# A change to a kernel

A Trainium2 kernel in Tile for eight cores. Each change is traced through the code before it is run; then its result is given, and at the end why.

## The inputs

From the reference program:

~~~python
kernel_name = 'mk_cond_resid_d4_seqx_r4_cccbc9'
~~~

The reference program's inputs, by name, type and shape, before any split over the cores:

~~~text
x: bfloat16 [4, 512, 512]
fside_BxSx1_0: bfloat16 [4, 512, 1]
cond_2048: bfloat16 [4, 512]
L1_cond_W_emb: bfloat16 [512, 1024]
L1_cond_b_emb: bfloat16 [1024]
L1_cond_g_norm: bfloat16 [512]
L1_cond_W_qkv: bfloat16 [512, 1536]
L1_cond_g_q: bfloat16 [32]
L1_cond_g_k: bfloat16 [32]
L1_cond_W_out: bfloat16 [512, 512]
L2_cond_W_ih: bfloat16 [512, 1536]
L2_cond_W_hh: bfloat16 [512, 1536]
L2_cond_b_ih: bfloat16 [1536]
L2_cond_b_hh: bfloat16 [1536]
~~~

## The kernel

This version passes the check below. Lines that stand in the diff are not repeated here, as marked.

~~~python
import math
from concourse import mybir
import concourse.bass as bass
BF = mybir.dt.bfloat16
F = mybir.dt.float32
A = mybir.AluOpType
AF = mybir.ActivationFunctionType
AX = mybir.AxisListType
PSUM = bass.MemoryType.PSUM
K = 5120.0
N_IT = 7
def input_shard_spec():
    return {
        "x": (("core_a", "core_b"), None, None),
        "fside_BxSx1_0": (("core_a", "core_b"), None, None),
        "cond_2048": (("core_a", "core_b"), None),
    }
def bc(ap, n):
    return ap.unsqueeze(2).broadcast_to([ap.shape[0], ap.shape[1], n])
def kernel(tc, ins, outs):
    nc = tc.nc
    out = outs[0]
    v, s, g, t_, sy = nc.vector, nc.scalar, nc.gpsimd, nc.tensor, nc.sync
    pid_v = v.partition_id()
    pid_t = t_.partition_id()
    pid_g = g.partition_id()
# ... lines 27 to 47 stand in the diff
        sy.dma_start(out=wqkv[:], in_=ins["L1_cond_W_qkv"].rearrange("(k p) n -> p k n", p=128))
        wout = P.tile([128, 4, 512], BF, name="wout")
        sy.dma_start(out=wout[:], in_=ins["L1_cond_W_out"].rearrange("(k p) n -> p k n", p=128))
        wih = P.tile([128, 4, 1536], BF, name="wih")
# ... lines 52 to 57 stand in the diff
        ident = P.tile([128, 128], BF, name="ident")
        g.tensor_copy(out=ident[:], in_=identF[:])
        onesF = P.tile([128, 128], F, name="onesF")
        g.memset(onesF[:], 1.0)
        ones32 = P.tile([128, 32], BF, name="ones32")
        g.memset(ones32[:], 1.0)
        blk = P.tile([128, 4, 32], BF, name="blk")
        g.memset(blk[:], 1.0)
        g.affine_select(out=blk[:], in_=blk[:], compare_op=A.is_ge, fill=0.0, base=0, pattern=[[-32, 4], [0, 32]], channel_multiplier=1)
        g.affine_select(out=blk[:], in_=blk[:], compare_op=A.is_ge, fill=0.0, base=31, pattern=[[32, 4], [0, 32]], channel_multiplier=-1)
        blkf = blk[:].rearrange("p a b -> p (a b)")
        iota = P.tile([128, 512], F, name="iota")
        g.iota(iota[:], pattern=[[1, 512]], base=0, channel_multiplier=0, allow_small_or_imprecise_dtypes=True)
        iop = P.tile([128, 4], F, name="iop")
        g.iota(iop[:], pattern=[[128, 4]], base=0, channel_multiplier=1, allow_small_or_imprecise_dtypes=True)
        sel = P.tile([128, 2], F, name="sel")
        g.iota(sel[:], pattern=[[1, 2]], base=0, channel_multiplier=0, allow_small_or_imprecise_dtypes=True)
        hsel = P.tile([128, 1], F, name="hsel")
        v.tensor_copy(out=hsel[:], in_=sel[:, bass.ds(h_v, 1)])
        eps6 = P.tile([128, 1], F, name="eps6")
        g.memset(eps6[:], 1e-6)
# ... lines 79 to 120 stand in the diff
            c0 = 4.72 / 512.0 ** 3
            base = sc[:, 0:1]
            v.scalar_tensor_tensor(out=base, in0=ab2[:, 0:1], scalar=c0, in1=ab2[:, 1:2], op0=A.mult, op1=A.mult)
            mult1 = P.tile([128, 3], F, name="mult1")
            for i, m in enumerate((0.7, 1.0, 1.43)):
                g.memset(mult1[:, i:i + 1], m)
            mult2 = P.tile([128, 3], F, name="mult2")
            for i, m in enumerate((0.98, 1.0, 1.02)):
                g.memset(mult2[:, i:i + 1], m)
            def count(T, nT, cnt):
                v.tensor_scalar(out=junk[:], in0=B[:], scalar1=T[:, 0:1], scalar2=0.0, op0=A.is_gt, op1=A.add, accum_out=cnt[:, 0:1])
                v.tensor_scalar(out=junk[:], in0=B[:], scalar1=T[:, 1:2], scalar2=0.0, op0=A.is_gt, op1=A.add, accum_out=cnt[:, 1:2])
                s.activation(E[:].rearrange("p a b -> p (a b)"), B[:], AF.Sign, bias=nT[:, 2:3], accum_out=cnt[:, 2:3])
# ... lines 134 to 140 stand in the diff
                ti = T[:].bitcast(I32)
                v.tensor_scalar(out=ti, in0=ti, scalar1=-65536, scalar2=32768, op0=A.bitwise_and, op1=A.bitwise_or)
                v.tensor_scalar(out=nT[:], in0=T[:], scalar1=-1.0, scalar2=None, op0=A.mult)
            T1 = P.tile([128, 3], F, name="T1")
# ... lines 145 to 169 stand in the diff
            T2 = P.tile([128, 3], F, name="T2")
# ... lines 171 to 214 stand in the diff
                for k in range(4):
                    t_.matmul(pe[:, m:m + 1], lhsT=wemb[:, k, m * 128:(m + 1) * 128], rhs=condb[:, k:k + 1], start=(k == 0), stop=(k == 3), skip_group_check=True)
            em = P.tile([128, 8], F, name="em")
            v.tensor_tensor(out=em[:], in0=pe[:], in1=vT[:, 8:16], op=A.add)
            v.scalar_tensor_tensor(out=G[:], in0=em[:, 0:4], scalar=1.0, in1=vT[:, 16:20], op0=A.add, op1=A.mult)
# ... lines 220 to 226 stand in the diff
            s.activation(rst[:], rst[:], AF.Exp, scale=-0.5)
            for r in range(4):
                v.tensor_scalar(out=xr[:, r], in0=x0[:, r], scalar1=rst[:, r:r + 1], scalar2=None, op0=A.mult)
            for k in range(4):
                pt = Q.tile([128, 512], BF, name="pt")
# ... lines 232 to 381 stand in the diff
            i0i = P.tile([128, 512], mybir.dt.int32, name="i0i")
            w1 = P.tile([128, 512], F, name="w1")
# ... lines 384 to 413 stand in the diff
~~~

## The check

Each version is built for the chip and then run in the instruction-level simulator with its race detector on. The run must end, and the outputs must be finite and agree with the reference within bounds. A version can fail by a data race, a semaphore race, a deadlock, NaN or inf, wrong values, a read of memory that it has not written, or a refusal by the build. The simulator fills memory that was never written with NaN and refuses most reads of bytes that still belong to an earlier tile. Tile gives a tile its slot at its first write; tiles of one tag take their slots in the order in which the code first writes them, while other ready work may be reordered; a deadlock over slots is found when the kernel is built. The race detector takes semaphore waits and drains, with what follows from them, as order. Queue order serves between TensorE's matmuls and transposes, except in the row-tile case below; on another engine it does not order a compute instruction's write after an earlier compute instruction's read, whatever the distance. It also counts as data races, when nothing orders them, two engines on one PSUM bank and 32-partition quadrant, reads included; two matmuls from different row tiles of one tiling mode into one bank and quadrant; and two Pool instructions in which different Q7 cores both read or both write the same 16 partitions, the cores being counted from each operand's start partition. A wait on an engine's compute instruction covers its earlier compute instructions. Most reads of SBUF or PSUM bytes last written under another tensor's name are refused, padding included.

## Change 1, to the kernel above

~~~diff
--- before.py
+++ after.py
@@ -27,21 +27,23 @@
     h_v = pid_v % 2
     h_t = pid_t % 2
     h_g = pid_g % 2
-    with tc.tile_pool(name="w", bufs=1) as P, tc.tile_pool(name="rot", bufs=3) as R:
+    with tc.tile_pool(name="w", bufs=1) as P:
         xs = P.tile([128, 4, 512], BF, name="xs")
-        sy.dma_start(out=xs[:], in_=ins["x"][0].rearrange("(k p) n -> p k n", p=128))
+        xv = ins["x"][0].rearrange("(k p) n -> p k n", p=128)
         vec = P.tile([48, 128], BF, name="vec")
-        s.dma_start(out=vec[0:4, :], in_=ins["cond_2048"].rearrange("o (k p) -> (o k) p", p=128))
-        s.dma_start(out=vec[4:8, :], in_=ins["fside_BxSx1_0"].rearrange("o (k p) u -> (o k) (p u)", p=128))
         tb = P.tile([128, 512], BF, name="tb")
+        fsb = P.tile([128, 4], BF, name="fsb")
+        sy.dma_start(out=xs[:, 0:2], in_=xv[:, 0:2])
+        s.dma_start(out=xs[:, 2:4], in_=xv[:, 2:4])
+        sy.dma_start(out=fsb[:], in_=ins["fside_BxSx1_0"].rearrange("o (k p) u -> p (o k u)", p=128))
         s.dma_start(out=tb[:], in_=ins["cond_2048"][0].partition_broadcast(128))
-        g.dma_start(out=vec[8:16, :], in_=ins["L1_cond_b_emb"].rearrange("(k p) -> k p", p=128))
-        g.dma_start(out=vec[16:20, :], in_=ins["L1_cond_g_norm"].rearrange("(k p) -> k p", p=128))
-        g.dma_start(out=vec[20:32, :], in_=ins["L2_cond_b_ih"].rearrange("(k p) -> k p", p=128))
-        g.dma_start(out=vec[32:44, :], in_=ins["L2_cond_b_hh"].rearrange("(k p) -> k p", p=128))
-        for j in range(4):
-            g.dma_start(out=vec[44:45, 32 * j:32 * j + 32], in_=ins["L1_cond_g_q"][:].unsqueeze(0))
-            g.dma_start(out=vec[45:46, 32 * j:32 * j + 32], in_=ins["L1_cond_g_k"][:].unsqueeze(0))
+        sy.dma_start(out=vec[0:4, :], in_=ins["cond_2048"].rearrange("o (k p) -> (o k) p", p=128))
+        s.dma_start(out=vec[8:16, :], in_=ins["L1_cond_b_emb"].rearrange("(k p) -> k p", p=128))
+        sy.dma_start(out=vec[16:20, :], in_=ins["L1_cond_g_norm"].rearrange("(k p) -> k p", p=128))
+        s.dma_start(out=vec[20:32, :], in_=ins["L2_cond_b_ih"].rearrange("(k p) -> k p", p=128))
+        sy.dma_start(out=vec[32:44, :], in_=ins["L2_cond_b_hh"].rearrange("(k p) -> k p", p=128))
+        s.dma_start(out=vec[44:45, :].rearrange("o (j d) -> o j d", j=4), in_=ins["L1_cond_g_q"][:].unsqueeze(0).unsqueeze(0).broadcast_to([1, 4, 32]))
+        sy.dma_start(out=vec[45:46, :].rearrange("o (j d) -> o j d", j=4), in_=ins["L1_cond_g_k"][:].unsqueeze(0).unsqueeze(0).broadcast_to([1, 4, 32]))
         wemb = P.tile([128, 4, 1024], BF, name="wemb")
         sy.dma_start(out=wemb[:], in_=ins["L1_cond_W_emb"].rearrange("(k p) n -> p k n", p=128))
         wqkv = P.tile([128, 4, 1536], BF, name="wqkv")
@@ -52,6 +54,7 @@
         sy.dma_start(out=wih[:], in_=ins["L2_cond_W_ih"].rearrange("(k p) n -> p k n", p=128))
         whh = P.tile([128, 4, 1536], BF, name="whh")
         sy.dma_start(out=whh[:], in_=ins["L2_cond_W_hh"].rearrange("(k p) n -> p k n", p=128))
+        s.preload_act_table_set("natural_log_exp_and_others")
         identF = P.tile([128, 128], F, name="identF")
         g.memset(identF[:], 0.0)
         g.affine_select(out=identF[:], in_=identF[:], compare_op=A.not_equal, fill=1.0, base=0, pattern=[[-1, 128]], channel_multiplier=1)
@@ -79,42 +82,46 @@
         vT = P.tile([128, 48], F, name="vT")
         condb = P.tile([128, 4], BF, name="condb")
         sc = P.tile([128, 64], F, name="sc")
-        adj = P.tile([128, 4, 512], F, name="adj")
-        B = P.tile([128, 2048], BF, name="B")
-        junk = P.tile([128, 2048], BF, name="junk")
         x0 = P.tile([128, 4, 512], BF, name="x0")
         x0own = P.tile([128, 2, 512], BF, name="x0own")
         G = P.tile([128, 4], F, name="G")
         SH = P.tile([128, 4], F, name="SH")
         xnT = P.tile([128, 4, 512], BF, name="xnT")
-        adjf = adj[:].rearrange("p a b -> p (a b)")
-        with tc.tile_pool(name="ps0", bufs=2, space=PSUM) as Q, tc.tile_pool(name="ps1", bufs=1, space=PSUM) as Q1:
+        LPc = tc.tile_pool(name="l0", bufs=1)
+        with tc.tile_pool(name="ps0", bufs=2, space=PSUM) as Q, tc.tile_pool(name="ps1", bufs=1, space=PSUM) as Q1, LPc as LP:
+            adj = LP.tile([128, 4, 512], F, name="adj")
+            B = LP.tile([128, 2048], BF, name="B")
+            junk = LP.tile([128, 2048], BF, name="junk")
+            adjf = adj[:].rearrange("p a b -> p (a b)")
+            mx = P.tile([128, 4], F, name="mx")
+            es = P.tile([128, 4], F, name="es")
+            E = LP.tile([128, 4, 512], F, name="E")
+            t1 = LP.tile([128, 4, 256], BF, name="t1")
+            t2 = LP.tile([128, 4, 128], BF, name="t2")
+            for hh in range(2):
+                r2 = slice(2 * hh, 2 * hh + 2)
+                v.tensor_tensor(out=t1[:, r2], in0=xs[:, r2, 0:256], in1=xs[:, r2, 256:512], op=A.max)
+                v.tensor_tensor(out=t2[:, r2], in0=t1[:, r2, 0:128], in1=t1[:, r2, 128:256], op=A.max)
+                v.reduce_max(out=mx[:, r2], in_=t2[:, r2], axis=AX.X)
+                v.tensor_scalar(out=mx[:, r2], in0=mx[:, r2], scalar1=-1.0, scalar2=None, op0=A.mult)
+            rs = P.tile([128, 4], F, name="rs")
+            for r in range(4):
+                r1 = slice(r, r + 1)
+                s.activation(E[:, r], xs[:, r], AF.Exp, bias=mx[:, r1], accum_out=es[:, r1])
+                v.reciprocal(out=rs[:, r1], in_=es[:, r1])
+                v.tensor_tensor(out=rs[:, r1], in0=rs[:, r1], in1=fsb[:, r1], op=A.mult)
+                v.scalar_tensor_tensor(out=adj[:, r], in0=E[:, r], scalar=rs[:, r1], in1=tb[:], op0=A.mult, op1=A.mult)
+                d = adj[:, r, r * 128:(r + 1) * 128]
+                g.affine_select(out=d, in_=d, compare_op=A.not_equal, fill=-3e38, base=0, pattern=[[-1, 128]], channel_multiplier=1)
+                s.copy(B[:, r * 512:(r + 1) * 512], adj[:, r])
             pv = Q1.tile([128, 48], BF, name="pv")
             t_.transpose(pv[:, 0:46], vec[0:46, :], ident[0:46, 0:46])
             v.tensor_copy(out=vT[:, 0:46], in_=pv[:, 0:46])
             v.tensor_copy(out=condb[:], in_=pv[:, 0:4])
-            condT, sT = vT[:, 0:4], vT[:, 4:8]
-            mx = P.tile([128, 4], F, name="mx")
-            es = P.tile([128, 4], F, name="es")
-            E = P.tile([128, 4, 512], F, name="E")
-            for r in range(4):
-                v.reduce_max(out=mx[:, r:r + 1], in_=xs[:, r], axis=AX.X)
-            v.tensor_scalar(out=mx[:], in0=mx[:], scalar1=-1.0, scalar2=None, op0=A.mult)
-            for r in range(4):
-                s.activation(E[:, r], xs[:, r], AF.Exp, bias=mx[:, r:r + 1], accum_out=es[:, r:r + 1])
-            rs = P.tile([128, 4], F, name="rs")
-            v.reciprocal(out=rs[:], in_=es[:])
-            v.tensor_tensor(out=rs[:], in0=rs[:], in1=sT, op=A.mult)
-            dneg = P.tile([128, 4, 128], F, name="dneg")
-            for r in range(4):
-                v.scalar_tensor_tensor(out=adj[:, r], in0=E[:, r], scalar=rs[:, r:r + 1], in1=tb[:], op0=A.mult, op1=A.mult)
-                d = adj[:, r, r * 128:(r + 1) * 128]
-                g.affine_select(out=d, in_=d, compare_op=A.not_equal, fill=-3e38, base=0, pattern=[[-1, 128]], channel_multiplier=1)
-            s.copy(B[:], adjf)
             ab = P.tile([128, 8], F, name="ab")
-            s.activation(ab[:], vT[:, 0:8], AF.Abs)
             ab2 = P.tile([128, 2], F, name="ab2")
-            v.reduce_sum(out=ab2[:], in_=ab[:].rearrange("p (a b) -> p a b", a=2), axis=AX.X)
+            s.activation(ab[:, 0:4], fsb[:], AF.Abs, accum_out=ab2[:, 0:1])
+            s.activation(ab[:, 4:8], vT[:, 0:4], AF.Abs, accum_out=ab2[:, 1:2])
             pb = Q.tile([128, 32], F, name="pc")
             t_.matmul(pb[:, 0:2], lhsT=onesF[:], rhs=ab2[:], start=True, stop=True)
             v.tensor_copy(out=ab2[:], in_=pb[:, 0:2])
@@ -134,7 +141,7 @@
                 v.tensor_scalar(out=cnt[:, 2:3], in0=cnt[:, 2:3], scalar1=0.5, scalar2=1024.0, op0=A.mult, op1=A.add)
                 pc = Q.tile([128, 32], F, name="pc")
                 t_.matmul(pc[:, 0:3], lhsT=onesF[:], rhs=cnt[:, 0:3], start=True, stop=True)
-                v.tensor_copy(out=cnt[:, 4:7], in_=pc[:, 0:3])
+                return pc[:, 0:3]
             I32 = mybir.dt.int32
             def mkT(T, nT, m, ref):
                 v.tensor_scalar(out=T[:], in0=m[:], scalar1=ref, scalar2=None, op0=A.mult)
@@ -145,25 +152,22 @@
             nT1 = P.tile([128, 3], F, name="nT1")
             c1 = P.tile([128, 8], F, name="c1")
             mkT(T1, nT1, mult1, base)
-            count(T1, nT1, c1)
-            N1 = c1[:, 4:7]
-            u1 = P.tile([128, 3], F, name="u1")
-            v.tensor_scalar(out=u1[:], in0=N1, scalar1=1.0, scalar2=None, op0=A.max)
-            v.reciprocal(out=u1[:], in_=u1[:])
-            gg = sc[:, 1:2]
-            v.tensor_scalar(out=gg, in0=N1[:, 1:2], scalar1=K, scalar2=None, op0=A.is_ge)
             dT = P.tile([128, 2, 2], F, name="dT")
             qT = P.tile([128, 2, 2], F, name="qT")
             v.tensor_tensor(out=dT[:, 0], in0=T1[:, 1:3], in1=T1[:, 0:2], op=A.subtract)
+            N1 = count(T1, nT1, c1)
+            u1 = P.tile([128, 3], F, name="u1")
+            gg = sc[:, 1:2]
+            v.reciprocal(out=u1[:], in_=N1)
+            v.tensor_scalar(out=gg, in0=N1[:, 1:2], scalar1=K, scalar2=None, op0=A.is_ge)
             v.tensor_tensor(out=dT[:, 1], in0=u1[:, 1:3], in1=u1[:, 0:2], op=A.subtract)
             v.scalar_tensor_tensor(out=qT[:, 0], in0=dT[:, 0], scalar=gg, in1=T1[:, 0:2], op0=A.mult, op1=A.add)
             v.scalar_tensor_tensor(out=qT[:, 1], in0=dT[:, 1], scalar=gg, in1=u1[:, 0:2], op0=A.mult, op1=A.add)
             w2 = P.tile([128, 2], F, name="w2")
             v.tensor_tensor(out=w2[:], in0=qT[:, :, 1], in1=qT[:, :, 0], op=A.subtract)
             a2 = P.tile([128, 4], F, name="a2")
-            v.tensor_scalar(out=a2[:, 0:1], in0=w2[:, 1:2], scalar1=1e-9, scalar2=None, op0=A.max)
-            v.reciprocal(out=a2[:, 1:2], in_=a2[:, 0:1])
             v.tensor_scalar(out=a2[:, 2:3], in0=qT[:, 1, 0:1], scalar1=-1.0, scalar2=1.0 / K, op0=A.mult, op1=A.add)
+            v.reciprocal(out=a2[:, 1:2], in_=w2[:, 1:2])
             v.tensor_tensor(out=a2[:, 2:3], in0=a2[:, 2:3], in1=a2[:, 1:2], op=A.mult)
             est = sc[:, 2:3]
             v.scalar_tensor_tensor(out=est, in0=a2[:, 2:3], scalar=w2[:, 0:1], in1=qT[:, 0, 0:1], op0=A.mult, op1=A.add)
@@ -171,44 +175,51 @@
             nT2 = P.tile([128, 3], F, name="nT2")
             c2 = P.tile([128, 8], F, name="c2")
             mkT(T2, nT2, mult2, est)
-            count(T2, nT2, c2)
-            N2 = c2[:, 4:7]
-            g2 = sc[:, 3:4]
-            v.tensor_scalar(out=g2, in0=N2[:, 1:2], scalar1=K, scalar2=None, op0=A.is_ge)
             dd = P.tile([128, 2, 2], F, name="dd")
             qq = P.tile([128, 2, 2], F, name="qq")
             v.tensor_tensor(out=dd[:, 0], in0=T2[:, 1:3], in1=T2[:, 0:2], op=A.subtract)
-            v.tensor_tensor(out=dd[:, 1], in0=N2[:, 1:3], in1=N2[:, 0:2], op=A.subtract)
+            N2 = count(T2, nT2, c2)
+            g2 = sc[:, 3:4]
+            v.tensor_scalar(out=g2, in0=N2[:, 1:2], scalar1=K, scalar2=None, op0=A.is_ge)
             v.scalar_tensor_tensor(out=qq[:, 0], in0=dd[:, 0], scalar=g2, in1=T2[:, 0:2], op0=A.mult, op1=A.add)
-            v.scalar_tensor_tensor(out=qq[:, 1], in0=dd[:, 1], scalar=g2, in1=N2[:, 0:2], op0=A.mult, op1=A.add)
-            lo, hi, Nhi = sc[:, 4:5], qq[:, 0, 1:2], qq[:, 1, 1:2]
-            kk = sc[:, 5:6]
-            v.tensor_copy(out=lo, in_=qq[:, 0, 0:1])
-            v.tensor_scalar(out=kk, in0=Nhi, scalar1=-1.0, scalar2=K, op0=A.mult, op1=A.add)
-            wd = sc[:, 6:7]
-            v.tensor_tensor(out=wd, in0=hi, in1=lo, op=A.subtract)
-            v.tensor_scalar(out=wd, in0=wd, scalar1=1.0 / 32, scalar2=None, op0=A.mult)
-            Vc = P.tile([128, 2048], F, name="Vc")
+            N2s = P.tile([128, 3], F, name="N2s")
+            v.tensor_copy(out=N2s[:], in_=N2)
+            hi = qq[:, 0, 1:2]
+            Vc = LP.tile([128, 2048], F, name="Vc")
             c16 = P.tile([128, 16], F, name="c16")
             for hh in range(2):
                 sl = slice(hh * 1024, hh * 1024 + 1024)
                 v.scalar_tensor_tensor(out=Vc[:, sl], in0=adjf[:, sl], scalar=hi, in1=adjf[:, sl], op0=A.is_le, op1=A.mult)
                 v.max(out=c16[:, hh * 8:hh * 8 + 8], in_=Vc[:, sl])
+            v.tensor_tensor(out=dd[:, 1], in0=N2s[:, 1:3], in1=N2s[:, 0:2], op=A.subtract)
+            v.scalar_tensor_tensor(out=qq[:, 1], in0=dd[:, 1], scalar=g2, in1=N2s[:, 0:2], op0=A.mult, op1=A.add)
+            Nhi = qq[:, 1, 1:2]
+            los = [P.tile([128, 1], F, name=f"lo{i}") for i in range(4)]
+            lom = [P.tile([128, 1], F, name=f"lom{i}") for i in range(3)]
+            wds = [P.tile([128, 1], F, name=f"wd{i}") for i in range(3)]
+            wfull = P.tile([128, 1], F, name="wfull")
+            kk = sc[:, 5:6]
+            v.tensor_copy(out=los[0][:], in_=qq[:, 0, 0:1])
+            v.tensor_tensor(out=wfull[:], in0=hi, in1=los[0][:], op=A.subtract)
+            for i in range(3):
+                v.tensor_scalar(out=wds[i][:], in0=wfull[:], scalar1=32.0 ** -(i + 1), scalar2=None, op0=A.mult)
+            v.tensor_scalar(out=kk, in0=Nhi, scalar1=-1.0, scalar2=K, op0=A.mult, op1=A.add)
             th = P.tile([128, 32], F, name="th")
             cm = P.tile([128, 32, 16], BF, name="cm")
             cn = P.tile([128, 32], F, name="cn")
-            mm = sc[:, 7:8]
+            mm = P.tile([128, 1], F, name="mm")
             for rnd in range(3):
-                v.tensor_scalar(out=th[:], in0=iota[:, 0:32], scalar1=wd, scalar2=lo, op0=A.mult, op1=A.add)
+                v.tensor_scalar(out=th[:], in0=iota[:, 0:32], scalar1=wds[rnd][:], scalar2=los[rnd][:], op0=A.mult, op1=A.add)
                 v.tensor_tensor(out=cm[:], in0=c16[:].unsqueeze(1).broadcast_to([128, 32, 16]), in1=bc(th[:], 16), op=A.is_gt)
                 v.reduce_sum(out=cn[:], in_=cm[:], axis=AX.X)
+                v.tensor_tensor(out=lom[rnd][:], in0=los[rnd][:], in1=wds[rnd][:], op=A.subtract)
                 pc = Q.tile([128, 32], F, name="pc")
                 t_.matmul(pc[:], lhsT=onesF[:], rhs=cn[:], start=True, stop=True)
-                v.tensor_scalar(out=cn[:], in0=pc[:], scalar1=kk, scalar2=0.0, op0=A.is_ge, op1=A.add, accum_out=mm)
-                v.tensor_scalar(out=mm, in0=mm, scalar1=-1.0, scalar2=None, op0=A.add)
-                v.scalar_tensor_tensor(out=lo, in0=mm, scalar=wd, in1=lo, op0=A.mult, op1=A.add)
-                v.tensor_scalar(out=wd, in0=wd, scalar1=1.0 / 32, scalar2=None, op0=A.mult)
-            v.scalar_tensor_tensor(out=x0[:].rearrange("p a b -> p (a b)"), in0=adjf, scalar=lo, in1=xs[:].rearrange("p a b -> p (a b)"), op0=A.is_gt, op1=A.add)
+                v.tensor_scalar(out=cn[:], in0=pc[:], scalar1=kk, scalar2=0.0, op0=A.is_ge, op1=A.add, accum_out=mm[:])
+                v.scalar_tensor_tensor(out=los[rnd + 1][:], in0=mm[:], scalar=wds[rnd][:], in1=lom[rnd][:], op0=A.mult, op1=A.add)
+            lo = los[3][:]
+            for r in range(4):
+                v.scalar_tensor_tensor(out=x0[:, r], in0=adj[:, r], scalar=lo, in1=xs[:, r], op0=A.is_gt, op1=A.add)
             g.tensor_copy(out=x0own[:], in_=x0[:, bass.ds(h_g * 2, 2), :])
             pe = Q1.tile([128, 8], F, name="pe")
             for m in range(8):
@@ -220,7 +231,7 @@
             v.tensor_copy(out=SH[:], in_=em[:, 4:8])
             ssq = P.tile([128, 4], F, name="ssq")
             rst = P.tile([128, 4], F, name="rst")
-            xr = P.tile([128, 4, 512], BF, name="xr")
+            xr = LP.tile([128, 4, 512], BF, name="xr")
             for r in range(4):
                 s.activation(junk[:, 0:512], x0[:, r], AF.Square, accum_out=ssq[:, r:r + 1])
             s.activation(rst[:], ssq[:], AF.Ln, scale=1.0 / 512, bias=eps6[:])
@@ -232,150 +243,7 @@
                 for r in range(4):
                     t_.transpose(pt[:, r * 128:(r + 1) * 128], xr[:, r, k * 128:(k + 1) * 128], ident[:])
                 v.tensor_scalar(out=xnT[:, k], in0=pt[:], scalar1=G[:, k:k + 1], scalar2=SH[:, k:k + 1], op0=A.mult, op1=A.add)
-        QT = P.tile([128, 4, 256], BF, name="QT")
-        KT = P.tile([128, 4, 512], BF, name="KT")
-        V = P.tile([128, 4, 512], BF, name="V")
-        with tc.tile_pool(name="psq", bufs=2, space=PSUM) as Q:
-            for m in range(8):
-                isq = m < 4
-                n = 256 if isq else 512
-                pq = Q.tile([128, 512], F, name="pq")
-                for k in range(4):
-                    rhs = xnT[:, k, bass.ds(h_t * 256, 256)] if isq else xnT[:, k, :]
-                    t_.matmul(pq[:, 0:n], lhsT=wqkv[:, k, m * 128:(m + 1) * 128], rhs=rhs, start=(k == 0), stop=(k == 3))
-                sq = R.tile([128, 512], BF, name="sq")
-                s.activation(sq[:, 0:n], pq[:, 0:n], AF.Square)
-                pss = Q.tile([128, 512], F, name="pss")
-                t_.matmul(pss[:, 0:n], lhsT=blkf, rhs=sq[:, 0:n], start=True, stop=True)
-                rq = R.tile([128, 512], F, name="rq")
-                s.activation(rq[:, 0:n], pss[:, 0:n], AF.Ln, scale=1.0 / 32, bias=eps6[:])
-                s.activation(rq[:, 0:n], rq[:, 0:n], AF.Exp, scale=-0.5)
-                gsc = vT[:, 44:45] if isq else vT[:, 45:46]
-                dst = QT[:, m, :] if isq else KT[:, m - 4, :]
-                v.scalar_tensor_tensor(out=dst, in0=pq[:, 0:n], scalar=gsc, in1=rq[:, 0:n], op0=A.mult, op1=A.mult)
-            for r in range(4):
-                pq = Q.tile([128, 512], F, name="pq")
-                for k in range(4):
-                    t_.matmul(pq[:], lhsT=xnT[:, k, r * 128:(r + 1) * 128], rhs=wqkv[:, k, 1024:1536], start=(k == 0), stop=(k == 3))
-                v.tensor_copy(out=V[:, r], in_=pq[:])
-        oT = P.tile([128, 4, 256], BF, name="oT")
-        with tc.tile_pool(name="pss", bufs=3, space=PSUM) as Q, tc.tile_pool(name="pso", bufs=1, space=PSUM) as Q1:
-            for m in range(4):
-                po = Q1.tile([128, 256], F, name="po")
-                pd = Q1.tile([128, 256], F, name="pd")
-                for jp in range(2):
-                    for kp in range(2):
-                        psc = Q.tile([128, 2, 2, 256], F, name="psc")
-                        for j2 in range(2):
-                            j = jp * 2 + j2
-                            pr = slice(32 * j, 32 * j + 32)
-                            for k2 in range(2):
-                                kt = kp * 2 + k2
-                                t_.matmul(psc[:, j2, k2, :], lhsT=KT[pr, m, kt * 128:(kt + 1) * 128], rhs=QT[pr, m, :], start=True, stop=True)
-                        pT = R.tile([128, 2, 2, 256], BF, name="pT")
-                        s.activation(pT[:], psc[:], AF.Exp, scale=32.0 ** -0.5)
-                        for j2 in range(2):
-                            j = jp * 2 + j2
-                            h = 4 * m + j
-                            pr = slice(32 * j, 32 * j + 32)
-                            for k2 in range(2):
-                                kt = kp * 2 + k2
-                                t_.matmul(po[pr, :], lhsT=V[:, kt, h * 32:(h + 1) * 32], rhs=pT[:, j2, k2, :], start=(kt == 0), stop=(kt == 3), skip_group_check=True)
-                                t_.matmul(pd[pr, :], lhsT=ones32[:], rhs=pT[:, j2, k2, :], start=(kt == 0), stop=(kt == 3), skip_group_check=True)
-                rd = R.tile([128, 256], F, name="rd")
-                v.reciprocal(out=rd[:], in_=pd[:])
-                v.tensor_tensor(out=oT[:, m], in0=po[:], in1=rd[:], op=A.mult)
-        x1T = P.tile([128, 4, 256], F, name="x1T")
-        x1b = P.tile([128, 4, 256], BF, name="x1b")
-        girz = P.tile([128, 4, 2, 256], BF, name="girz")
-        gin = P.tile([128, 4, 256], BF, name="gin")
-        bi = P.tile([128, 12], F, name="bi")
-        v.tensor_tensor(out=bi[:, 0:8], in0=vT[:, 20:28], in1=vT[:, 32:40], op=A.add)
-        v.tensor_copy(out=bi[:, 8:12], in_=vT[:, 28:32])
-        bhn = vT[:, 40:44]
-        with tc.tile_pool(name="psx", bufs=2, space=PSUM) as Q:
-            for m in range(4):
-                px = Q.tile([128, 256], F, name="px")
-                for k in range(4):
-                    t_.matmul(px[:], lhsT=wout[:, k, m * 128:(m + 1) * 128], rhs=oT[:, k], start=(k == 0), stop=False, skip_group_check=True)
-                t_.matmul(px[:], lhsT=ident[:], rhs=oT[:, m], start=False, stop=False, skip_group_check=True)
-                for i in range(2):
-                    t_.matmul(px[:, i * 128:(i + 1) * 128], lhsT=x0own[:, i, m * 128:(m + 1) * 128], rhs=ident[:], start=False, stop=(i == 1), skip_group_check=True)
-                s.copy(x1T[:, m], px[:])
-                v.tensor_copy(out=x1b[:, m], in_=px[:])
-            for m in range(12):
-                px = Q.tile([128, 256], F, name="px")
-                for k in range(4):
-                    t_.matmul(px[:], lhsT=wih[:, k, m * 128:(m + 1) * 128], rhs=x1b[:, k], start=(k == 0), stop=(k == 3))
-                if m < 4:
-                    dst = girz[:, m, 0, :]
-                elif m < 8:
-                    dst = girz[:, m - 4, 1, :]
-                else:
-                    dst = gin[:, m - 8, :]
-                if m % 2:
-                    s.activation(dst, px[:], AF.Identity, bias=bi[:, m:m + 1])
-                else:
-                    v.tensor_scalar(out=dst, in0=px[:], scalar1=bi[:, m:m + 1], scalar2=None, op0=A.add)
-        h0e = P.tile([128, 4], F, name="h0e")
-        hc = P.tile([128, 1], F, name="hc")
-        v.tensor_scalar(out=hc[:], in0=hsel[:], scalar1=-1.0, scalar2=1.0, op0=A.mult, op1=A.add)
-        v.tensor_scalar(out=h0e[:], in0=vT[:, 0:4], scalar1=hc[:], scalar2=None, op0=A.mult)
-        every = [P.tile([128, 8, 4], F, name=f"ev{i}") for i in range(N_IT)]
-        mine = [P.tile([128, 4], F, name=f"mine{i}") for i in range(N_IT)]
-        gat = P.tile([128, 8, 1024], BF, name="gat")
-        res = P.tile([128, 1024], BF, name="res")
-        inits = []
-        H = [[P.tile([128, 260], BF, name=f"H{a}{f}") for f in range(4)] for a in range(2)]
-        with tc.tile_pool(name="psg", bufs=1, space=PSUM) as Q, tc.collective(
-            replica_groups=[list(range(8))], shared_outs=[e[:] for e in every[:N_IT - 2]] + [gat[:]], sems=N_IT - 1) as cc:
-            prz = [Q.tile([128, 2, 256], F, name=f"prz{f}") for f in range(4)]
-            pn = [Q.tile([128, 256], F, name=f"pn{f}") for f in range(4)]
-            for it in range(N_IT):
-                if it < 2:
-                    init = h0e
-                else:
-                    init = P.tile([128, 4], F, name=f"init{it}")
-                    cc.wait_inc(cc.sems[it - 2], incs[it - 2], acquire=[every[it - 2][:]])
-                    ev = every[it - 2][:, bass.ds((pid_v // 2) * 2, 1), :].rearrange("p a b -> p (a b)")
-                    v.scalar_tensor_tensor(out=init[:], in0=ev, scalar=hsel[:], in1=h0e[:], op0=A.mult, op1=A.add)
-                Hp, Hn = H[(it + 1) % 2], H[it % 2]
-                if it > 0:
-                    for f in range(4):
-                        v.tensor_copy(out=Hp[f][:, 0:1], in_=init[:, f:f + 1])
-                    for f in range(4):
-                        t_.matmul(prz[f][:].rearrange("p a b -> p (a b)"), lhsT=ident[:], rhs=girz[:, f].rearrange("p a b -> p (a b)"), start=True, stop=False, skip_group_check=True)
-                    for k in range(4):
-                        for f in range(4):
-                            for gt in range(3):
-                                o = prz[f][:, gt, :] if gt < 2 else pn[f][:]
-                                c = gt * 512 + f * 128
-                                t_.matmul(o, lhsT=whh[:, k, c:c + 128], rhs=Hp[k][:, 0:256], start=(k == 0 and gt == 2), stop=(k == 3), skip_group_check=True)
-                for f in range(4):
-                    rz = R.tile([128, 2, 256], F, name="rz")
-                    tt = R.tile([128, 256], BF, name="tt")
-                    if it > 0:
-                        s.activation(rz[:], prz[f][:], AF.Sigmoid)
-                        v.scalar_tensor_tensor(out=tt[:], in0=pn[f][:], scalar=bhn[:, f:f + 1], in1=rz[:, 0], op0=A.add, op1=A.mult)
-                        v.tensor_tensor(out=tt[:], in0=tt[:], in1=gin[:, f], op=A.add)
-                    else:
-                        s.activation(rz[:], girz[:, f], AF.Sigmoid)
-                        v.scalar_tensor_tensor(out=tt[:], in0=rz[:, 0], scalar=bhn[:, f:f + 1], in1=gin[:, f], op0=A.mult, op1=A.add)
-                    nn = R.tile([128, 256], F, name="nn")
-                    s.activation(nn[:], tt[:], AF.Tanh)
-                    uu = R.tile([128, 256], F, name="uu")
-                    v.scalar_tensor_tensor(out=uu[:], in0=rz[:, 1], scalar=1.0, in1=nn[:], op0=A.subtract, op1=A.mult)
-                    v.tensor_tensor_scan(out=Hn[f][:, 1:257], data0=rz[:, 1], data1=uu[:], initial=init[:, f:f + 1], op0=A.mult, op1=A.subtract)
-                    if it < N_IT - 2:
-                        g.tensor_copy(out=mine[it][:, f:f + 1], in_=Hn[f][:, 256:257])
-                if it < N_IT - 2:
-                    if it == 0:
-                        incs = []
-                    incs.append(cc.remote_dma_broadcast_einops(every[it][:], mine[it][:], remote_sem=cc.sems[it], repeat="R p f -> S p R f"))
-            Hn = H[(N_IT - 1) % 2]
-            x2b = P.tile([128, 4, 256], BF, name="x2b")
-            for f in range(4):
-                v.tensor_tensor(out=x2b[:, f], in0=x1T[:, f], in1=Hn[f][:, 1:257], op=A.add)
+        with tc.tile_pool(name="late", bufs=1) as P, tc.tile_pool(name="rot", bufs=3) as R:
             M = P.tile([128, 4, 512], BF, name="M")
             ix = P.tile([128, 512], F, name="ix")
             i0 = P.tile([128, 512], F, name="i0")
@@ -384,30 +252,198 @@
             w0 = P.tile([128, 512], F, name="w0")
             tmp = P.tile([128, 512], F, name="tmp")
             m0 = P.tile([128, 512], F, name="m0")
-            v.tensor_scalar(out=ix[:], in0=tb[:], scalar1=1.0, scalar2=0.5 * 511, op0=A.add, op1=A.mult)
-            v.tensor_copy(out=i0i[:], in_=ix[:])
-            v.tensor_copy(out=i0[:], in_=i0i[:])
-            v.tensor_tensor(out=tmp[:], in0=i0[:], in1=ix[:], op=A.is_gt)
-            v.tensor_tensor(out=i0[:], in0=i0[:], in1=tmp[:], op=A.subtract)
-            v.tensor_tensor(out=w1[:], in0=ix[:], in1=i0[:], op=A.subtract)
-            v.tensor_scalar(out=w0[:], in0=w1[:], scalar1=-1.0, scalar2=1.0, op0=A.mult, op1=A.add)
-            v.tensor_scalar(out=tmp[:], in0=i0[:], scalar1=1.0, scalar2=0.0, op0=A.add, op1=A.max)
-            v.tensor_scalar(out=tmp[:], in0=tmp[:], scalar1=511.0, scalar2=None, op0=A.min)
-            v.tensor_scalar(out=i0[:], in0=i0[:], scalar1=0.0, scalar2=511.0, op0=A.max, op1=A.min)
+            g.tensor_scalar(out=ix[:], in0=tb[:], scalar1=1.0, scalar2=0.5 * 511, op0=A.add, op1=A.mult)
+            g.tensor_copy(out=i0i[:], in_=ix[:])
+            g.tensor_copy(out=i0[:], in_=i0i[:])
+            g.tensor_tensor(out=tmp[:], in0=i0[:], in1=ix[:], op=A.subtract)
+            g.tensor_scalar(out=tmp[:], in0=tmp[:], scalar1=0.0, scalar2=None, op0=A.is_gt)
+            g.tensor_tensor(out=i0[:], in0=i0[:], in1=tmp[:], op=A.subtract)
+            g.tensor_tensor(out=w1[:], in0=ix[:], in1=i0[:], op=A.subtract)
+            g.tensor_scalar(out=w0[:], in0=w1[:], scalar1=-1.0, scalar2=1.0, op0=A.mult, op1=A.add)
+            g.tensor_scalar(out=tmp[:], in0=i0[:], scalar1=1.0, scalar2=None, op0=A.add)
+            g.tensor_scalar(out=tmp[:], in0=tmp[:], scalar1=511.0, scalar2=0.0, op0=A.min, op1=A.max)
+            g.tensor_scalar(out=i0[:], in0=i0[:], scalar1=511.0, scalar2=0.0, op0=A.min, op1=A.max)
             for k in range(4):
-                v.scalar_tensor_tensor(out=m0[:], in0=i0[:], scalar=iop[:, k:k + 1], in1=w0[:], op0=A.is_equal, op1=A.mult)
-                v.scalar_tensor_tensor(out=ix[:], in0=tmp[:], scalar=iop[:, k:k + 1], in1=w1[:], op0=A.is_equal, op1=A.mult)
-                v.tensor_tensor(out=M[:, k], in0=m0[:], in1=ix[:], op=A.add)
-            for i in range(2):
-                po = prz[i][:].rearrange("p a b -> p (a b)")
-                for k in range(4):
-                    t_.matmul(po, lhsT=x2b[:, k, i * 128:(i + 1) * 128], rhs=M[:, k], start=(k == 0), stop=False, skip_group_check=True)
-                for k in range(4):
-                    t_.matmul(po[:, k * 128:(k + 1) * 128], lhsT=x2b[:, k, i * 128:(i + 1) * 128], rhs=ident[:], start=False, stop=(k == 3), skip_group_check=True)
-                v.tensor_copy(out=res[:, i * 512:(i + 1) * 512], in_=po)
-            inc = cc.remote_dma_broadcast_einops(gat[:], res[:], remote_sem=cc.sems[N_IT - 2], repeat="R p f -> S p R f")
-            cc.wait_inc(cc.sems[N_IT - 2], inc, acquire=[gat[:]])
-        for r in range(8):
-            (sy if r % 2 else s).dma_start(
-                out=out[r // 2, (r % 2) * 256:(r % 2) * 256 + 256, :].rearrange("(i p) n -> p i n", p=128),
-                in_=gat[:, r].rearrange("p (i n) -> p i n", i=2))
+                g.tensor_scalar(out=m0[:], in0=i0[:], scalar1=iop[:, k:k + 1], scalar2=None, op0=A.is_equal)
+                g.tensor_tensor(out=m0[:], in0=m0[:], in1=w0[:], op=A.mult)
+                g.tensor_scalar(out=ix[:], in0=tmp[:], scalar1=iop[:, k:k + 1], scalar2=None, op0=A.is_equal)
+                g.tensor_tensor(out=ix[:], in0=ix[:], in1=w1[:], op=A.mult)
+                g.tensor_tensor(out=m0[:], in0=m0[:], in1=ix[:], op=A.add)
+                g.tensor_tensor(out=m0[:, k * 128:(k + 1) * 128], in0=m0[:, k * 128:(k + 1) * 128], in1=identF[:], op=A.add)
+                g.tensor_copy(out=M[:, k], in_=m0[:])
+            QT = P.tile([128, 4, 256], BF, name="QT")
+            KT = P.tile([128, 4, 512], BF, name="KT")
+            V = P.tile([128, 4, 512], BF, name="V")
+            oT = P.tile([128, 4, 256], BF, name="oT")
+            zer = P.tile([128, 128], BF, name="zer")
+            g.memset(zer[:], 0.0)
+            with tc.tile_pool(name="psq", bufs=2, space=PSUM) as Q, tc.tile_pool(name="pso", bufs=1, space=PSUM) as Q1:
+                def proj(m):
+                    isq = m < 4
+                    n = 256 if isq else 512
+                    pq = Q.tile([128, 512], F, name="pq")
+                    for k in range(4):
+                        rhs = xnT[:, k, bass.ds(h_t * 256, 256)] if isq else xnT[:, k, :]
+                        t_.matmul(pq[:, 0:n], lhsT=wqkv[:, k, m * 128:(m + 1) * 128], rhs=rhs, start=(k == 0), stop=(k == 3))
+                    sq = R.tile([128, 512], BF, name="sq")
+                    s.activation(sq[:, 0:n], pq[:, 0:n], AF.Square)
+                    pss = Q1.tile([128, 512], F, name="pss")
+                    t_.matmul(pss[:, 0:n], lhsT=blkf, rhs=sq[:, 0:n], start=True, stop=True)
+                    rq = R.tile([128, 512], F, name="rq")
+                    s.activation(rq[:, 0:n], pss[:, 0:n], AF.Ln, scale=1.0 / 32, bias=eps6[:])
+                    s.activation(rq[:, 0:n], rq[:, 0:n], AF.Exp, scale=-0.5)
+                    gsc = vT[:, 44:45] if isq else vT[:, 45:46]
+                    dst = QT[:, m, :] if isq else KT[:, m - 4, :]
+                    v.scalar_tensor_tensor(out=dst, in0=pq[:, 0:n], scalar=gsc, in1=rq[:, 0:n], op0=A.mult, op1=A.mult)
+                def vproj(r):
+                    pq = Q.tile([128, 512], F, name="pq")
+                    for k in range(4):
+                        t_.matmul(pq[:], lhsT=xnT[:, k, r * 128:(r + 1) * 128], rhs=wqkv[:, k, 1024:1536], start=(k == 0), stop=(k == 3))
+                    v.tensor_copy(out=V[:, r], in_=pq[:])
+                def attend(m):
+                    po = Q1.tile([128, 2, 256], F, name="po")
+                    t_.matmul(po[:].rearrange("p a b -> p (a b)"), lhsT=zer[:], rhs=xnT[:, 0, :], start=True, stop=False, skip_group_check=True)
+                    for jp in range(2):
+                        for kp in range(2):
+                            psc = Q.tile([128, 2, 2, 256], F, name="psc")
+                            for k2 in range(2):
+                                kt = kp * 2 + k2
+                                for j2 in range(2):
+                                    j = jp * 2 + j2
+                                    pr = slice(32 * j, 32 * j + 32)
+                                    t_.matmul(psc[:, j2, k2, :], lhsT=KT[pr, m, kt * 128:(kt + 1) * 128], rhs=QT[pr, m, :], start=True, stop=True)
+                            pT = R.tile([128, 2, 2, 256], BF, name="pT")
+                            s.activation(pT[:], psc[:], AF.Exp, scale=32.0 ** -0.5)
+                            for k2 in range(2):
+                                kt = kp * 2 + k2
+                                for j2 in range(2):
+                                    j = jp * 2 + j2
+                                    h = 4 * m + j
+                                    pr = slice(32 * j, 32 * j + 32)
+                                    t_.matmul(po[pr, 0, :], lhsT=V[:, kt, h * 32:(h + 1) * 32], rhs=pT[:, j2, k2, :], start=False, stop=(kt == 3), skip_group_check=True)
+                                for j2 in range(2):
+                                    j = jp * 2 + j2
+                                    pr = slice(32 * j, 32 * j + 32)
+                                    t_.matmul(po[pr, 1, :], lhsT=ones32[:], rhs=pT[:, j2, k2, :], start=False, stop=(kt == 3), skip_group_check=True)
+                    rd = R.tile([128, 256], F, name="rd")
+                    ou = R.tile([128, 2, 256], F, name="ou")
+                    v.tensor_copy(out=ou[:], in_=po[:])
+                    v.reciprocal(out=rd[:], in_=ou[:, 1])
+                    v.tensor_tensor(out=oT[:, m], in0=ou[:, 0], in1=rd[:], op=A.mult)
+                proj(4); proj(0); proj(5); proj(1)
+                for r in range(4):
+                    vproj(r)
+                attend(0)
+                proj(6); proj(2)
+                attend(1)
+                proj(7); proj(3)
+                attend(2)
+                attend(3)
+            x1T = P.tile([128, 4, 256], F, name="x1T")
+            x1b = P.tile([128, 4, 256], BF, name="x1b")
+            girz = P.tile([128, 4, 2, 256], BF, name="girz")
+            gin = P.tile([128, 4, 256], BF, name="gin")
+            bi = P.tile([128, 12], F, name="bi")
+            v.tensor_tensor(out=bi[:, 0:8], in0=vT[:, 20:28], in1=vT[:, 32:40], op=A.add)
+            v.tensor_copy(out=bi[:, 8:12], in_=vT[:, 28:32])
+            bhn = vT[:, 40:44]
+            rz0 = []
+            with tc.tile_pool(name="psx", bufs=4, space=PSUM) as Q:
+                for m in range(4):
+                    px = Q.tile([128, 256], F, name="px")
+                    for k in range(4):
+                        t_.matmul(px[:], lhsT=wout[:, k, m * 128:(m + 1) * 128], rhs=oT[:, k], start=(k == 0), stop=False, skip_group_check=True)
+                    t_.matmul(px[:], lhsT=ident[:], rhs=oT[:, m], start=False, stop=False, skip_group_check=True)
+                    for i in range(2):
+                        t_.matmul(px[:, i * 128:(i + 1) * 128], lhsT=x0own[:, i, m * 128:(m + 1) * 128], rhs=ident[:], start=False, stop=(i == 1), skip_group_check=True)
+                    s.copy(x1T[:, m], px[:])
+                    v.tensor_copy(out=x1b[:, m], in_=px[:])
+                for f in range(4):
+                    rz = P.tile([128, 2, 256], F, name=f"rz0{f}")
+                    for gt in range(3):
+                        m = gt * 4 + f
+                        px = Q.tile([128, 256], F, name="px")
+                        for k in range(4):
+                            t_.matmul(px[:], lhsT=wih[:, k, m * 128:(m + 1) * 128], rhs=x1b[:, k], start=(k == 0), stop=(k == 3))
+                        if gt < 2:
+                            s.activation(rz[:, gt], px[:], AF.Sigmoid, bias=bi[:, m:m + 1])
+                        dst = girz[:, f, gt, :] if gt < 2 else gin[:, f]
+                        v.tensor_scalar(out=dst, in0=px[:], scalar1=bi[:, m:m + 1], scalar2=None, op0=A.add)
+                    rz0.append(rz)
+            h0e = P.tile([128, 4], F, name="h0e")
+            hc = P.tile([128, 1], F, name="hc")
+            v.tensor_scalar(out=hc[:], in0=hsel[:], scalar1=-1.0, scalar2=1.0, op0=A.mult, op1=A.add)
+            v.tensor_scalar(out=h0e[:], in0=vT[:, 0:4], scalar1=hc[:], scalar2=None, op0=A.mult)
+            every = [P.tile([128, 8, 4], F, name=f"ev{i}") for i in range(N_IT)]
+            mine = [P.tile([128, 4], F, name=f"mine{i}") for i in range(N_IT)]
+            gat = P.tile([128, 8, 1024], BF, name="gat")
+            res = P.tile([128, 1024], BF, name="res")
+            inits = []
+            H = [[P.tile([128, 260], BF, name=f"H{a}{f}") for f in range(4)] for a in range(2)]
+            with tc.tile_pool(name="psg", bufs=1, space=PSUM) as Q, tc.collective(
+                replica_groups=[list(range(8))], shared_outs=[e[:] for e in every[:N_IT - 2]] + [gat[:]], sems=N_IT - 1) as cc:
+                prz = [Q.tile([128, 2, 256], F, name=f"prz{f}") for f in range(4)]
+                pn = [Q.tile([128, 256], F, name=f"pn{f}") for f in range(4)]
+                incs = []
+                def mkinit(it):
+                    if it < 2:
+                        return h0e
+                    i_ = P.tile([128, 4], F, name=f"init{it}")
+                    cc.wait_inc(cc.sems[it - 2], incs[it - 2], acquire=[every[it - 2][:]])
+                    ev = every[it - 2][:, bass.ds((pid_v // 2) * 2, 1), :].rearrange("p a b -> p (a b)")
+                    v.scalar_tensor_tensor(out=i_[:], in0=ev, scalar=hsel[:], in1=h0e[:], op0=A.mult, op1=A.add)
+                    return i_
+                init = h0e
+                for it in range(N_IT):
+                    Hp, Hn = H[(it + 1) % 2], H[it % 2]
+                    nxt = mkinit(it + 1) if it + 1 < N_IT else None
+                    if nxt is not None:
+                        for f in range(4):
+                            g.tensor_copy(out=Hn[f][:, 0:1], in_=nxt[:, f:f + 1])
+                    if it > 0:
+                        for f in range(4):
+                            t_.matmul(prz[f][:].rearrange("p a b -> p (a b)"), lhsT=ident[:], rhs=girz[:, f].rearrange("p a b -> p (a b)"), start=True, stop=False, skip_group_check=True)
+                        for k in range(4):
+                            for f in range(4):
+                                for gt in range(3):
+                                    o = prz[f][:, gt, :] if gt < 2 else pn[f][:]
+                                    c = gt * 512 + f * 128
+                                    t_.matmul(o, lhsT=whh[:, k, c:c + 128], rhs=Hp[k][:, 0:256], start=(k == 0 and gt == 2), stop=(k == 3), skip_group_check=True)
+                    for f in range(4):
+                        tt = R.tile([128, 256], BF, name="tt")
+                        zc = R.tile([128, 256], F, name="zc")
+                        if it > 0:
+                            rz = R.tile([128, 2, 256], F, name="rz")
+                            s.activation(rz[:], prz[f][:], AF.Sigmoid)
+                            v.scalar_tensor_tensor(out=tt[:], in0=pn[f][:], scalar=bhn[:, f:f + 1], in1=rz[:, 0], op0=A.add, op1=A.mult)
+                            s.activation(zc[:], prz[f][:, 1], AF.Sigmoid, scale=-1.0)
+                            v.tensor_tensor(out=tt[:], in0=tt[:], in1=gin[:, f], op=A.add)
+                        else:
+                            rz = rz0[f]
+                            v.scalar_tensor_tensor(out=tt[:], in0=rz[:, 0], scalar=bhn[:, f:f + 1], in1=gin[:, f], op0=A.mult, op1=A.add)
+                            s.activation(zc[:], girz[:, f, 1], AF.Sigmoid, scale=-1.0)
+                        nn = R.tile([128, 256], F, name="nn")
+                        s.activation(nn[:], tt[:], AF.Tanh)
+                        uu = R.tile([128, 256], F, name="uu")
+                        g.tensor_tensor(out=uu[:], in0=zc[:], in1=nn[:], op=A.mult)
+                        v.tensor_tensor_scan(out=Hn[f][:, 1:257], data0=rz[:, 1], data1=uu[:], initial=init[:, f:f + 1], op0=A.mult, op1=A.add)
+                        if it < N_IT - 2:
+                            g.tensor_copy(out=mine[it][:, f:f + 1], in_=Hn[f][:, 256:257])
+                    if it < N_IT - 2:
+                        incs.append(cc.remote_dma_broadcast_einops(every[it][:], mine[it][:], remote_sem=cc.sems[it], repeat="R p f -> S p R f"))
+                    init = nxt
+                Hn = H[(N_IT - 1) % 2]
+                x2b = P.tile([128, 4, 256], BF, name="x2b")
+                for f in range(4):
+                    v.tensor_tensor(out=x2b[:, f], in0=x1T[:, f], in1=Hn[f][:, 1:257], op=A.add)
+                for i in range(2):
+                    po = prz[i][:].rearrange("p a b -> p (a b)")
+                    for k in range(4):
+                        t_.matmul(po, lhsT=x2b[:, k, i * 128:(i + 1) * 128], rhs=M[:, k], start=(k == 0), stop=(k == 3), skip_group_check=True)
+                    v.tensor_copy(out=res[:, i * 512:(i + 1) * 512], in_=po)
+                inc = cc.remote_dma_broadcast_einops(gat[:], res[:], remote_sem=cc.sems[N_IT - 2], repeat="R p f -> S p R f")
+                cc.wait_inc(cc.sems[N_IT - 2], inc, acquire=[gat[:]])
+            for r in range(8):
+                (sy if r % 2 else s).dma_start(
+                    out=out[r // 2, (r % 2) * 256:(r % 2) * 256 + 256, :].rearrange("(i p) n -> p i n", p=128),
+                    in_=gat[:, r].rearrange("p (i n) -> p i n", i=2))
~~~

### Trace

**Step 1. The hunks in order.**
- Hunk 1 (line 27): pool `R` leaves the outer `with`. The load of `xs` is split, `fsb` [128,4] is new, and the `vec` loads move to the SP and ACT queues with changed row sets.
- Hunk 2: `s.preload_act_table_set(...)` is new.
- Hunk 3 (line 79): pool `l0` holds `adj`, `B`, `junk`, `E`, `t1`, `t2`. The softmax moves ahead of the `pv` transpose, its side factor comes from `fsb`, and `ab2` comes from accumulators.
- Hunk 4: `count` returns the PSUM slice `pc[:, 0:3]`.
- Hunks 5 and 6: the clamps at 1 and 1e-9 go, `N2s` is new, and `los`, `lom`, `wds` replace `lo` and `wd`.
- Hunk 7: `xr` moves to `LP`.
- Hunks 8 and 9: pools `late` and `rot`, the grid matrix on Pool, the attention reordered with one `po` bank, `rz0`, `mkinit`, `zc`, and identity folded into `M`.

**Step 2. `vec`, row by row.** The tile is [48,128]. Writers after the change:
- `sy.dma_start(out=vec[0:4, :], ...)`: rows 0 to 3.
- `s.dma_start(out=vec[8:16, :], ...)`: rows 8 to 15.
- `vec[16:20]`, `vec[20:32]`, `vec[32:44]`: rows 16 to 43.
- `vec[44:45, :]` and `vec[45:46, :]`: rows 44 and 45, each as four runs of 32.

The removed line `s.dma_start(out=vec[4:8, :], in_=ins["fside_BxSx1_0"]...)` was the only writer of rows 4 to 7. Its replacement writes `fsb` instead.

Does any reader still cover rows 4 to 7? The kept line is `t_.transpose(pv[:, 0:46], vec[0:46, :], ident[0:46, 0:46])`. It reads partitions 0 to 45 contiguously, so it takes 4 × 128 elements that no printed line writes. Is there a memset of `vec`? Lines 48 to 78 and the hunks around them are printed, and their memsets are on `identF`, `onesF`, `ones32`, `blk` and `eps6`. None is on `vec`. The question follows through to a failure: the transpose reads bytes that were never written.

**Step 3. What the unwritten rows do.** They hold the NaN fill. By the Trainium skill's TensorE page, a transpose is a matmul in transpose mode with identity as the other operand. If the simulator moves data only, columns 4 to 7 of `pv` become NaN and `v.tensor_copy(out=vT[:, 0:46], ...)` reads them. If it multiplies, NaN × 0 reaches every column. Later readers of `vT` use 0:4, 8:16, 16:20, 20:32, 32:44, 44 and 45, so columns 4:8 have no direct consumer. The read itself is one of unwritten memory, whichever way the arithmetic goes.

**Step 4. `fsb` and the softmax.** `fsb` is [128,4] from `"o (k p) u -> p (o k u)"`, so partition p, column k holds element 128k+p, the same value as the old `sT`. The last dim has a stride of 128 elements, which is slow (512 short runs) but far below the descriptor limit. The max tree goes 512 to 256 to 128, then `reduce_max`; rows 0:2 and 2:4 match the two `xs` loads. All of `t1` and `t2` is written before it is read. `ab2` gets both columns from `accum_out`; their order is swapped, but only the product is used.

**Step 5. Counts in PSUM.** `N1` is read by `v.reciprocal` and `is_ge`, with one PSUM input each. Tag `pc` has two slots: `pb`, count 1, count 2, then rounds 0 to 2. Count 2 reuses the slot after that of `pb`'s successor in rotation, and round 1 takes count 2's neighbour. Each reader is traced, so releases follow the readers. `N2s` copies the value out before the rounds. A zero count would give inf through the removed clamp; the inputs' distribution is not printed, so this is only a possibility. The refinement gives `los[rnd+1] = mm*wds + (los - wds)`, equal to the old `lo + (mm-1)*wd`.

**Step 6. PSUM banks.** ps0/ps1: `pc` 2, `pt` 2, `pv` 1, `pe` 1, six banks. psq/pso: `pq` 2, `psc` 2 × 2, `pss` 1, `po` 1, eight banks exactly. psx has 4, and psg has 4 + 4. All fit.

**Step 7. Row tiles and accumulation in attention.** `psc[:, j2, k2, :]` places j2 = 0 and j2 = 1 one bank (2 KiB) apart, so row tiles 0 and 1 (later 2 and 3) never meet in a bank. In `po`, the `zer` matmul with `start=True` covers all 512 columns and 128 partitions, sets the bits and writes 0. The later `start=False` matmuls then add, in both halves. Their K is 128, so they share the row range and differ only by column tile. This closes by the PSUM page's `has_written` rule. `ou` copies the bank out with one PSUM operand.

**Step 8. SBUF.** The outer pool is about 70 KiB. `l0` is 39 KiB and closes before `late` (about 75 KiB) and `rot` (40.5 KiB). The peak is near 186 KiB against about 208, which fits.

**Step 9. The recurrence.** it=0: `mkinit(1)` returns `h0e`, column 0 of `Hn` is written, and `rz0` is used. it=1: `mkinit(2)` waits on `incs[0]`, appended at the end of it=0. it=5: `mkinit(6)` waits on `incs[4]`, the last one appended. it=6: `nxt` is None. Every wait has an earlier send, so no cycle appears. `uu = zc*nn` with `zc = sigmoid(-z)` and scan op `add` gives z·h + (1−z)·n, equal to the old form.

**Step 10. Pool work.** The grid operations on Pool use SBUF operands only. `M` gains identity on block k, which replaces the removed `ident` matmuls into `po`; values agree up to bf16 rounding.

**Step 11. Weighing.** The certain fault on every schedule is the transpose of `vec[0:46]` with rows 4 to 7 unwritten. It comes early, before any collective. Zero counts and operand acceptance on Pool remain only possible. The forecast is a refused read of unwritten memory; the same cause could instead be reported as NaN.

Verdict before the run: it reads memory that it has not written, or goes out of bounds (chance of passing: 10 in 100).

### Result

The version produced NaN or inf.

~~~text
concourse.bass_interp.WorkerFailure: Worker process crashed during simulation: 1 (exit code 1), 2 (exit code 1), 3 (exit code 1), 4 (exit code 1), 5 (exit code 1), 6 (exit code 1), 7 (exit code 1), 8 (exit code 1)
Worker 1 raised bass_rust.NonfiniteError: pv_220 has 512 nan elements, 8.695652173913043%
(The other workers' errors are in this exception's `raised`, and on stderr.)
~~~

## Trying a fix

Steps 2 and 3 found this fault. `pv_220` is the output of the transpose of `vec[0:46, :]`, 128 × 46 = 5888 elements; rows 4 to 7 of `vec` give its columns 4 to 7, and 4 × 128 = 512 is the reported 8.695652173913043%.

~~~diff
--- before.py
+++ after.py
@@ -32,4 +32,5 @@
         xv = ins["x"][0].rearrange("(k p) n -> p k n", p=128)
         vec = P.tile([48, 128], BF, name="vec")
+        g.memset(vec[:], 0.0)
         tb = P.tile([128, 512], BF, name="tb")
         fsb = P.tile([128, 4], BF, name="fsb")
~~~

The memset gives rows 4 to 7 finite values while the side vector still comes through `fsb`. It starts at partition 0 and precedes the row loads, which Tile makes wait for it. Columns 4 to 7 of `vT` have no later reader, and no space is added. The remaining risk is a fault behind the first one: the counts without clamps, the Pool arithmetic, or the collective with its buffers in pool `late`. The bank and slot counts found nothing. Chance of passing: 80 in 100.

The patched version passed the check.

The run confirms that the unwritten rows were the fault that stopped the version, and that nothing behind it fails the check; it was not run on a chip. The memset makes the read one of written bytes, at the price that every row load of `vec` waits for Pool. Columns 4 to 7 are still transposed for nobody, so the patch changes no output and only quiets the check. Packing the loaded rows together, narrowing the transpose and renumbering the columns of `vT` that later lines read should need neither the memset nor that wait.

## Why change 1 failed

The rule that decides is the check's own: memory that was never written holds NaN, and a version fails by NaN or inf, also when this shows only in columns of an intermediate tile that no output depends on. In the kernel before the change, the deleted load of `fside_BxSx1_0` into `vec[4:8, :]` protected these lines.

On a chip (not run) those columns would hold leftover bytes that nothing uses, so only the checker objects.

The trace in hindsight. Step 2 decided it and holds. The reported form was different: step 11's "a refused read of unwritten memory" is false as first outcome, since the read ran and a NonfiniteError came. The form that step 11 kept as its alternative is the one that occurred.

Step 5 is false in one place: "round 1 takes count 2's neighbour". Over two slots, `pb`, count 1, count 2, round 0, round 1 fall on 0, 1, 0, 1, 0, so round 1 takes count 2's own slot.

The result settles step 3's doubt: the NaN stayed within the unwritten rows' share, so the simulator's transpose moved data without spreading it. The patched version leaves the unclamped reciprocals of step 5's zero-count doubt as they are and passes, as do the Pool operations that step 11 left open.

To carry over. When a change redirects one load of a packed tile to a new buffer, list the rows still written and compare them with the full range of every later read, including a transpose whose extra columns nobody uses.
